# A change to a kernel

A Trainium2 kernel in Tile. Each change is traced through the code before it is run; then its result is given, and at the end why.

## The inputs

From the reference program:

~~~python
kernel_name = 'mk_conv_preact_d4_conv_nhwc256_4b056c'
~~~

The reference program's inputs, by name, type and shape:

~~~text
x: float32 [16, 64, 64, 256]
L0_conv_embeddings: float32 [256, 1024]
L1_conv_Wf: float32 [256, 32]
L1_conv_bf: float32 [32]
L1_conv_Wg: float32 [256, 32]
L1_conv_bg: float32 [32]
L1_conv_Wh: float32 [256, 256]
L1_conv_bh: float32 [256]
L2_conv_w1: float32 [256]
L2_conv_b1: float32 [1]
L2_conv_w2: float32 [256]
L2_conv_b2: float32 [1]
L2_conv_w3: float32 [256]
L2_conv_b3: float32 [1]
L3_conv_w_qkv: float32 [256, 384]
L3_conv_w_out: float32 [128, 256]
L3_conv_b_out: float32 [256]
L3_conv_gamma: float32 [256]
L3_conv_beta: float32 [256]
~~~

## The kernel

This version passes the check below.

~~~python
import heapq
from contextlib import ExitStack
import concourse.bass as bass
import concourse.tile as tile
from concourse import bass_isa, mybir
from concourse._compat import with_exitstack
from concourse.masks import make_identity
F32 = mybir.dt.float32
BF16 = mybir.dt.bfloat16
U32 = mybir.dt.uint32
AF = mybir.ActivationFunctionType
ALU = mybir.AluOpType
AX = mybir.AxisListType
P = 128
C = 256
NK = C // P
TOK = 4096
NT = TOK // P
CH = 4
NCHUNK = NT // CH
CW = CH * P
G = 32
GC = C // G
ROW = 64
CODES = 1024
CK = 32
HEADS = 4
DH = 32
URGENT = 3000
LAGR = 0.03
LAG2 = 0.2
LAG3 = 0.68
@with_exitstack
def kernel_body(
    ctx: ExitStack,
    tc: tile.TileContext,
    x, xT, emb, emb_rows, wf, bf, wg, bg, wh, bh,
    w1, b1, w2, b2, w3, b3,
    w_qkv, w_out, b_out, gamma, beta,
    out,
):
    nc = tc.nc
    nb = x.shape[0]
    ctx.enter_context(nc.allow_non_contiguous_dma(reason="small weight vectors"))
    const = ctx.enter_context(tc.tile_pool(name="const", bufs=1))
    xa = ctx.enter_context(tc.tile_pool(name="xa", bufs=8))
    xb = ctx.enter_context(tc.tile_pool(name="xb", bufs=5))
    s1p = ctx.enter_context(tc.tile_pool(name="s1p", bufs=2))
    s2p = ctx.enter_context(tc.tile_pool(name="s2p", bufs=1))
    s3p = ctx.enter_context(tc.tile_pool(name="s3p", bufs=2))
    wts = ctx.enter_context(tc.tile_pool(name="wts", bufs=1))
    small = ctx.enter_context(tc.tile_pool(name="small", bufs=2))
    dram = ctx.enter_context(tc.tile_pool(name="dram", bufs=2, space=bass.MemoryType.DRAM))
    ps_m = ctx.enter_context(tc.tile_pool(name="ps_m", bufs=4, space=bass.MemoryType.PSUM))
    ps_w = ctx.enter_context(tc.tile_pool(name="ps_w", bufs=2, space=bass.MemoryType.PSUM))
    def bank(name):
        return ps_m.tile([P, 512], F32, tag="pm", name=name)
    def wide(name):
        return ps_w.tile([P, 1024], F32, tag="pw", name=name)
    ident = const.tile([P, P], F32, name="ident")
    make_identity(nc, ident)
    def blocks(name, size, value):
        t = const.tile([P, P], F32, name=name)
        nc.gpsimd.memset(t, value)
        v = t.rearrange("p (g c) -> p g c", c=size)
        n = P // size
        nc.gpsimd.affine_select(
            out=v, in_=v, compare_op=ALU.is_ge, fill=0.0, base=0,
            pattern=[[-size, n], [0, size]], channel_multiplier=1,
        )
        nc.gpsimd.affine_select(
            out=v, in_=v, compare_op=ALU.is_ge, fill=0.0, base=size - 1,
            pattern=[[size, n], [0, size]], channel_multiplier=-1,
        )
        return t
    gmat = blocks("gmat", GC, 1.0 / GC)
    ngmat = const.tile([P, P], F32, name="ngmat")
    nc.vector.tensor_scalar(ngmat, gmat, -1.0, None, ALU.mult)
    dmat = const.tile([P, P], F32, name="dmat")
    nc.vector.tensor_tensor(dmat, ident, gmat, ALU.subtract)
    hmask = blocks("hmask", DH, 1.0)
    neg_mat = s1p.tile([P, P], F32, tag="t4", name="neg_mat", bufs=5)
    nc.vector.memset(neg_mat, -1.0)
    neg32 = const.tile([P, 32], F32, name="neg32")
    nc.vector.memset(neg32, -1.0)
    half = const.tile([P, 1], F32, name="half")
    nc.vector.memset(half, 0.5)
    mhalf = const.tile([P, 4], F32, name="mhalf")
    nc.vector.memset(mhalf, -0.5)
    eps5 = const.tile([P, 1], F32, name="eps5")
    nc.vector.memset(eps5, 1e-5)
    PARTS = 3
    ones3 = const.tile([P, P], BF16, name="ones3")
    nc.gpsimd.memset(ones3, 0.0)
    nc.gpsimd.memset(ones3[0:PARTS, :], 1.0)
    below = const.tile([P, PARTS - 1], F32, name="below")
    nc.gpsimd.memset(below, 1.0)
    nc.gpsimd.affine_select(
        out=below, in_=below, compare_op=ALU.is_ge, fill=0.0, base=-1,
        pattern=[[-1, PARTS - 1]], channel_multiplier=1,
    )
    def row_tile(name):
        t = const.tile([P, 2, C], BF16, name=name)
        nc.gpsimd.memset(t, 0.0)
        return t
    h_row, qv_row, x_row = row_tile("h_row"), row_tile("qv_row"), row_tile("x_row")
    def put_row(dst, v, weight, tag, plus=None):
        v3 = small.tile([P, NK, PARTS], F32, tag="v3", name=f"v3_{tag}")
        nc.scalar.copy(v3, v.unsqueeze(2).to_broadcast([P, NK, PARTS]))
        pb = bank(f"prow_{tag}")
        weight(pb[:PARTS, :C], v3, plus)
        row = small.tile([PARTS, C], F32, tag="prow", name=f"row_{tag}", bufs=1)
        nc.scalar.copy(row, pb[:PARTS, :C])
        for n in range(PARTS - 1):
            top = small.tile([PARTS, C], BF16, tag="ptop", name=f"top_{tag}_{n}", bufs=1)
            nc.gpsimd.tensor_copy(top, row)
            off = small.tile([PARTS, C], F32, tag="poff", name=f"off_{tag}_{n}", bufs=1)
            nc.gpsimd.tensor_tensor(off, top, below[0:PARTS, n : n + 1].to_broadcast([PARTS, C]), ALU.mult)
            nc.gpsimd.tensor_tensor(row, row, off, ALU.subtract)
        nc.gpsimd.tensor_copy(dst[0:PARTS, :, :], row.unsqueeze(1).to_broadcast([PARTS, 2, C]))
    def by_weight(w):
        def make(out, v3, plus):
            for k in range(NK):
                nc.tensor.matmul(
                    out, lhsT=v3[:, k, :], rhs=w[:, k, :], start=(k == 0), stop=(plus is None and k == NK - 1),
                    skip_group_check=True,
                )
            for k in range(NK if plus is not None else 0):
                nc.tensor.matmul(
                    out[:, k * P : (k + 1) * P], lhsT=plus[:, k, :], rhs=ident, start=False, stop=(k == NK - 1),
                    skip_group_check=True,
                )
        return make
    def by_identity(out, v3, plus):
        for k in range(NK):
            nc.tensor.matmul(out[:, k * P : (k + 1) * P], lhsT=v3[:, k, :], rhs=ident, start=True, stop=True)
    e_raw = s2p.tile([P, NK, CODES], F32, tag="x0b", name="e_raw", bufs=2)
    nc.sync.dma_start(out=e_raw, in_=emb.rearrange("(k p) n -> p k n", p=P))
    e2 = const.tile([P, NK, CODES], F32, name="e2")
    nc.scalar.mul(e2, e_raw, 2.0)
    e_sq = s2p.tile([P, NK, CODES], F32, tag="x2b", name="e_sq", bufs=2)
    nc.vector.tensor_tensor(e_sq, e_raw, e_raw, ALU.mult)
    ne2 = const.tile([P, CODES], F32, name="ne2")
    for hf in range(2):
        pe = bank(f"pe_{hf}")
        for k in range(NK):
            nc.tensor.matmul(
                pe, lhsT=neg_mat, rhs=e_sq[:, k, hf * 512 : (hf + 1) * 512],
                start=(k == 0), stop=(k == NK - 1),
            )
        nc.scalar.copy(ne2[:, hf * 512 : (hf + 1) * 512], pe)
    def load_wfg(t):
        nc.sync.dma_start(out=t[:, :, 0:CK], in_=wf.rearrange("(k p) n -> p k n", p=P))
        nc.sync.dma_start(out=t[:, :, CK : 2 * CK], in_=wg.rearrange("(k p) n -> p k n", p=P))
    w_src = w_qkv.rearrange("(k p) (s n) -> p k s n", p=P, s=3)
    gam = s3p.tile([P, C], F32, tag="v2", name="gam", bufs=5)
    nc.scalar.dma_start(out=gam, in_=gamma.rearrange("(o n) -> o n", o=1).to_broadcast([P, C]))
    def centred(src, name):
        t = const.tile([P, 2, C], F32, name=name)
        nc.scalar.dma_start(out=t[:, 0, :], in_=src)
        m = small.tile([P, 1], F32, tag="cen", name=f"cen_{name}")
        nc.vector.tensor_reduce(m, t[:, 0, :], AX.X, ALU.add)
        nc.vector.tensor_scalar(m, m, -1.0 / C, None, ALU.mult)
        nc.vector.tensor_scalar(t[:, 0, :], t[:, 0, :], m, None, ALU.add)
        nc.vector.tensor_tensor(t[:, 1, :], t[:, 0, :], gam, ALU.mult)
        return t
    wo2 = centred(w_out, "wo2")
    bo2 = centred(b_out.rearrange("(o n) -> o n", o=1).to_broadcast([P, C]), "bo2")
    nc.vector.tensor_scalar(bo2, bo2, float(DH ** 0.5 / HEADS), None, ALU.mult)
    bfg = const.tile([P, 1], F32, name="bfg")
    for n, v in enumerate((bf, bf, bg, bg)):
        nc.scalar.dma_start(out=bfg[n * CK : (n + 1) * CK, :], in_=v.rearrange("(n o) -> n o", o=1))
    bh3 = const.tile([P, NK, PARTS], F32, name="bh3")
    for n in range(PARTS):
        nc.scalar.dma_start(out=bh3[:, :, n], in_=bh.rearrange("(k p) -> p k", p=P))
    one = const.tile([P, 1], F32, name="one")
    nc.vector.memset(one, 1.0)
    bet = const.tile([P, NK], F32, name="bet")
    nc.scalar.dma_start(out=bet, in_=beta.rearrange("(k p) -> p k", p=P))
    wrow_raw = const.tile([P, NK, 4], F32, name="wrow_raw")
    for n, w in enumerate((w1, w2, w3)):
        nc.scalar.dma_start(out=wrow_raw[:, :, n : n + 1], in_=w.rearrange("(k p o) -> p k o", p=P, o=1))
    wrow_n = const.tile([P, NK, P], F32, name="wrow_n")
    nc.vector.memset(wrow_n, 0.0)
    brow = const.tile([P, 1], F32, name="brow")
    nc.vector.memset(brow, 0.0)
    for n, bias in enumerate((b1, b2, b3)):
        for j in range(4):
            col = 32 * j + n
            nc.scalar.dma_start(out=brow[col : col + 1, :], in_=bias.rearrange("(n o) -> n o", o=1))
    attn = []
    for n in range(2):
        t = const.tile([P, CH, P], F32, name=f"attn_{n}")
        nc.vector.memset(t, 0.0)
        attn.append(t)
    m8s = []
    for n in range(4):
        t = const.tile([P, 8], F32, name=f"m8_{n}")
        nc.vector.memset(t, 3.0e38)
        m8s.append(t)
    def stats_tile(name):
        return small.tile([P, NK, NCHUNK, 6], F32, tag="gn_st", name=name, bufs=3)
    def chunk_stats(st, xt, ch):
        for k in range(NK):
            nc.vector.bn_stats(st[:, k, ch, :], xt[:, k, :])
    def gn_finish(st, kind, b):
        tag = f"{kind}_{b}"
        mv = small.tile([P, NK, 2], F32, tag="gn_mv", name=f"mv_{tag}")
        for k in range(NK):
            nc.vector.bn_aggr(mv[:, k, :], st[:, k, :, :].rearrange("p c s -> p (c s)"))
        mean = mv[:, :, 0]
        pg = bank(f"pg_{tag}")
        nc.tensor.matmul(pg[:, 0:NK], lhsT=dmat, rhs=mean, start=True, stop=True)
        nc.tensor.matmul(pg[:, NK : 2 * NK], lhsT=ngmat, rhs=mean, start=True, stop=True)
        d2 = small.tile([P, NK], F32, tag="gn_d", name=f"d_{tag}")
        nc.scalar.activation(d2, pg[:, 0:NK], AF.Square)
        pv = bank(f"pv_{tag}")
        nc.tensor.matmul(pv[:, 0:NK], lhsT=gmat, rhs=mv[:, :, 1], start=True, stop=False)
        nc.tensor.matmul(pv[:, 0:NK], lhsT=gmat, rhs=d2, start=False, stop=True)
        scale = small.tile([P, NK], F32, tag=f"gn_s{kind}", name=f"s_{tag}", bufs=3)
        nc.scalar.activation(scale, pv[:, 0:NK], AF.Identity, bias=eps5)
        nmean = small.tile([P, NK], F32, tag=f"gn_nm{kind}", name=f"nm_{tag}", bufs=3)
        nc.scalar.copy(nmean, pg[:, NK : 2 * NK])
        nc.gpsimd.tensor_tensor(scale, scale, mhalf[:, 0:NK], ALU.pow)
        nbias = small.tile([P, NK], F32, tag=f"gn_nb{kind}", name=f"nb_{tag}", bufs=3)
        nc.gpsimd.tensor_tensor(nbias, nmean, scale, ALU.mult)
        return scale, nmean, nbias
    def scaled(t, scale, engine):
        for k in range(NK):
            v = t[:, k]
            if engine is nc.scalar:
                nc.scalar.activation(v, v, AF.Copy, scale=scale[:, k : k + 1])
            else:
                engine.tensor_scalar(v, v, scale[:, k : k + 1], None, ALU.mult)
    norm0 = {}
    def stats0(b):
        tag = f"s0_{b}"
        st = stats_tile(f"st_{tag}")
        src = xT[b].rearrange("(k p) n -> p k n", p=P)
        for ch in range(NCHUNK):
            xt = xb.tile([P, NK, CW], F32, tag="xb", name=f"xs_{tag}_{ch}")
            nc.sync.dma_start(out=xt, in_=src[:, :, ch * CW : (ch + 1) * CW])
            chunk_stats(st, xt, ch)
            yield 1.5
        with tc.high_priority(offset=URGENT):
            norm0[b] = gn_finish(st, "n0", b)
        yield 2
    x2_d, norm2 = {}, {}
    def stage1(b):
        tag = f"s1_{b}"
        scale, _, nbias = norm0.pop(b)
        src = xT[b].rearrange("(k p) n -> p k n", p=P)
        tok = x[b].rearrange("(t p) c -> p t c", p=P)
        xt, xc, xn, nx2, pxt = {}, {}, {}, {}, {}
        def load(ch):
            xt[ch] = xa.tile([P, NK, CW], F32, tag="xa", name=f"xt_{tag}_{ch}")
            nc.sync.dma_start(out=xt[ch], in_=src[:, :, ch * CW : (ch + 1) * CW])
        def tokens(ch):
            xc[ch] = s1p.tile([P, CH, C], F32, tag="xc", name=f"xc_{tag}_{ch}")
            nc.sync.dma_start(out=xc[ch], in_=tok[:, ch * CH : (ch + 1) * CH, :])
        def norm(ch):
            xn[ch] = s1p.tile([P, NK, CW], F32, tag="xn", name=f"xn_{tag}_{ch}")
            sq = s1p.tile([P, NK, CW], F32, tag="t4", name=f"sq_{tag}_{ch}", bufs=5)
            for k in range(NK):
                nc.scalar.activation(
                    xn[ch][:, k, :], xt[ch][:, k, :], AF.Identity, bias=nbias[:, k : k + 1], scale=scale[:, k : k + 1]
                )
                nc.scalar.activation(
                    sq[:, k, :], xt[ch][:, k, :], AF.Square, bias=nbias[:, k : k + 1], scale=scale[:, k : k + 1]
                )
            px = bank(f"px_{tag}_{ch}")
            for t in range(CH):
                for k in range(NK):
                    nc.tensor.matmul(
                        px[32 * t : 32 * t + 32, :P], lhsT=neg32, rhs=sq[:, k, t * P : (t + 1) * P],
                        start=(k == 0), stop=(k == NK - 1),
                    )
            xrow = small.tile([P, P], F32, tag="xrow", name=f"xrow_{tag}_{ch}", bufs=1)
            nc.scalar.copy(xrow, px[:, :P])
            pxt[ch] = bank(f"pxt_{tag}_{ch}")
            nc.tensor.transpose(pxt[ch][:, :P], xrow, ident)
        def norm_rows(ch):
            px = pxt.pop(ch)
            nx2[ch] = small.tile([P, CH], F32, tag="x2", name=f"nx2_{tag}_{ch}")
            nc.vector.tensor_copy(nx2[ch], px[:, :P].rearrange("p (t n) -> p t n", n=32)[:, :, 0])
        st1 = stats_tile(f"st1_{tag}")
        def back(ch):
            for k in range(NK):
                pt = bank(f"pt_{tag}_{ch}_{k}")
                for t in range(CH):
                    nc.tensor.transpose(
                        pt[:, t * P : (t + 1) * P], xc[ch][:, t, k * P : (k + 1) * P], ident
                    )
                nc.scalar.copy(xt[ch][:, k, :], pt)
            chunk_stats(st1, xt[ch], ch)
        load(0)
        load(1)
        norm(0)
        norm_rows(0)
        tokens(0)
        wfg_n = wts.tile([P, NK, 2 * CK], F32, tag="wfg_n", name=f"wfg_{tag}")
        load_wfg(wfg_n)
        wh_n = wts.tile([P, NK, C], F32, tag="wh_n", name=f"wh_{tag}")
        nc.sync.dma_start(out=wh_n, in_=wh.rearrange("(k p) n -> p k n", p=P))
        yield 4
        for ch in range(NCHUNK):
            for t in range(CH):
                T = ch * CH + t
                nn = s1p.tile([P, CODES], F32, tag="t4", name=f"nn_{tag}_{T}", bufs=5)
                nc.scalar.activation(nn, ne2, AF.Identity, bias=nx2[ch][:, t : t + 1])
                pd = wide(f"pd_{tag}_{T}")
                for hf in range(2):
                    cols = slice(hf * 512, (hf + 1) * 512)
                    for k in range(NK):
                        nc.tensor.matmul(
                            pd[:, cols], lhsT=xn[ch][:, k, t * P : (t + 1) * P], rhs=e2[:, k, cols],
                            start=(k == 0), stop=(k == NK - 1),
                        )
                nd = s1p.tile([P, CODES], F32, tag="t4", name=f"nd_{tag}_{T}", bufs=5)
                m8 = m8s[T % 4]
                nc.vector.tensor_tensor_reduce(
                    out=nd, in0=pd, in1=nn, scale=1.0, scalar=-3.0e38, op0=ALU.add, op1=ALU.max,
                    accum_out=m8[:, 0:1],
                )
                i8 = small.tile([P, 8], U32, tag="i8", name=f"i8_{tag}_{T}", bufs=4)
                nc.vector.max_index(i8, m8, nd)
                nc.gpsimd.indirect_dma_start(
                    out=xc[ch][:, t, :], out_offset=None,
                    in_=emb_rows, in_offset=bass.IndirectOffsetOnAxis(ap=i8[:, 0:1], axis=0),
                    compute_op=ALU.add,
                )
                yield 4
                if t == 1:
                    if ch + 2 < NCHUNK:
                        load(ch + 2)
                    if ch + 1 < NCHUNK:
                        norm(ch + 1)
                        yield 2
                if t == 2:
                    if ch + 1 < NCHUNK:
                        norm_rows(ch + 1)
                    if ch > 0:
                        back(ch - 1)
                        yield 2
                    if ch + 1 < NCHUNK:
                        tokens(ch + 1)
        back(NCHUNK - 1)
        yield 3
        with tc.high_priority(offset=URGENT):
            scale, nmean, _ = gn_finish(st1, "n1", b)
            scaled(wfg_n, scale, nc.scalar)
            scaled(wh_n, scale, nc.vector)
            pb = bank(f"pb_{tag}")
            for n in range(4):
                for k in range(NK):
                    nc.tensor.matmul(
                        pb[n * CK : (n + 1) * CK, 0:1], lhsT=wfg_n[:, k, (n // 2) * CK : (n // 2 + 1) * CK],
                        rhs=nmean[:, k : k + 1], start=(k == 0), stop=(k == NK - 1),
                    )
            bfg_n = small.tile([P, 1], F32, tag="bfg_n", name=f"bfg_{tag}")
            nc.scalar.activation(bfg_n, pb[:, 0:1], AF.Identity, bias=bfg)
            put_row(h_row, nmean, by_weight(wh_n), f"h_{tag}", plus=bh3)
        yield 5
        hs = {}
        st2 = stats_tile(f"st2_{tag}")
        def attend(ch):
            X = xt[ch]
            pfg = bank(f"pfg_{tag}_{ch}")
            HW = CW // 2
            for k in range(NK):
                for n in range(4):
                    nc.tensor.matmul(
                        pfg[n * CK : (n + 1) * CK, :HW], lhsT=wfg_n[:, k, (n // 2) * CK : (n // 2 + 1) * CK],
                        rhs=X[:, k, (n % 2) * HW : (n % 2 + 1) * HW], start=(k == 0), stop=(k == NK - 1),
                    )
            fg = s1p.tile([2 * CK, 2, HW], F32, tag="t4", name=f"fg_{tag}_{ch}", bufs=5)
            for n in range(2):
                part = slice(2 * n * CK, 2 * (n + 1) * CK)
                nc.scalar.activation(fg[:, n, :], pfg[part, :HW], AF.Identity, bias=bfg_n[part, :])
            ph = wide(f"ph_{tag}_{ch}").rearrange("p (t c) -> p t c", c=C)
            for t in range(CH):
                for k in range(NK):
                    nc.tensor.matmul(
                        ph[:, t, :], lhsT=X[:, k, t * P : (t + 1) * P], rhs=wh_n[:, k, :],
                        start=(t % 2 == 0 and k == 0), stop=False, skip_group_check=True,
                    )
                if t % 2 == 1:
                    nc.tensor.matmul(
                        ph[:, t - 1 : t + 1, :], lhsT=ones3, rhs=h_row, start=False, stop=True, skip_group_check=True
                    )
            hs[ch] = s1p.tile([P, CH, C], F32, tag="xn", name=f"h_{tag}_{ch}")
            nc.scalar.copy(hs[ch], ph)
            at = attn[ch % 2]
            for n in range(2):
                psc = bank(f"psc_{tag}_{ch}_{n}").rearrange("p (t i) -> p t i", i=P)
                part = slice(n * CK, (n + 1) * CK)
                for t in range(2):
                    cols = slice(t * P, (t + 1) * P)
                    nc.tensor.matmul(psc[:, t, :], lhsT=fg[part, 1, cols], rhs=fg[part, 0, cols], start=True, stop=True)
                for r in range(2):
                    rows = slice(r * ROW, (r + 1) * ROW)
                    nc.scalar.activation(at[rows, 2 * n : 2 * n + 2, rows], psc[rows, 0:2, rows], AF.Tanh, scale=0.5)
            for r in range(2):
                rows = slice(r * ROW, (r + 1) * ROW)
                nc.scalar.activation(at[rows, :, rows], at[rows, :, rows], AF.Identity, scale=0.5, bias=half[rows, :])
        x2_d[b] = []
        def mix(ch):
            at = attn[ch % 2]
            po = wide(f"po_{tag}_{ch}").rearrange("p (k n) -> p k n", k=NK)
            for t in range(CH):
                for k in range(NK):
                    nc.tensor.matmul(
                        po[:, k, t * P : (t + 1) * P], lhsT=hs[ch][:, t, k * P : (k + 1) * P], rhs=at[:, t, :],
                        start=True, stop=True,
                    )
            nc.vector.tensor_tensor(xt[ch], po, xt[ch], ALU.add)
            chunk_stats(st2, xt[ch], ch)
            d = dram.tile([P, NK, CW], F32, tag=f"x2_{ch}", name=f"x2_{tag}_{ch}", bufs=4)
            nc.sync.dma_start(out=d, in_=xt[ch])
            x2_d[b].append(d)
        attend(0)
        yield 6
        for ch in range(NCHUNK):
            if ch + 1 < NCHUNK:
                attend(ch + 1)
                yield 6
            mix(ch)
            yield 4
        with tc.high_priority(offset=URGENT):
            norm2[b] = gn_finish(st2, "n2", b)
        yield 2
    gates_d, rows_d = {}, {}
    def rows2(b):
        tag = f"r2_{b}"
        scale, nmean, _ = norm2[b]
        with tc.high_priority(offset=URGENT):
            pb = bank(f"pbr_{tag}")
            for k in range(NK):
                nc.scalar.activation(
                    wrow_n[:, k, :].rearrange("p (j n) -> p j n", n=32)[:, :, 0:3],
                    wrow_raw[:, k : k + 1, 0:3].to_broadcast([P, 4, 3]), AF.Copy, scale=scale[:, k : k + 1],
                )
            for k in range(NK):
                nc.tensor.matmul(
                    pb[:, 0:1], lhsT=wrow_n[:, k, :], rhs=nmean[:, k : k + 1], start=(k == 0), stop=(k == NK - 1)
                )
            brow_n = small.tile([P, 1], F32, tag="brow_n", name=f"brow_{tag}")
            nc.scalar.activation(brow_n, pb[:, 0:1], AF.Identity, bias=brow)
        x01 = small.tile([P, NT, 2], F32, tag="x01", name=f"x01_{tag}", bufs=3)
        rd = dram.tile([3, 2, 4, CW], F32, tag="rows", name=f"rows_{tag}", bufs=3)
        for h in range(2):
            pr = bank(f"pr_{tag}_{h}")
            for j in range(4):
                xt = xb.tile([P, NK, CW], F32, tag="xb", name=f"xr_{tag}_{h}_{j}")
                nc.sync.dma_start(out=xt, in_=x2_d[b][4 * h + j])
                part = slice(32 * j, 32 * j + 32)
                for k in range(NK):
                    nc.tensor.matmul(
                        pr[part, :], lhsT=wrow_n[:, k, part], rhs=xt[:, k, :], start=(k == 0), stop=(k == NK - 1)
                    )
            rows = s1p.tile([P, CW], F32, tag="t4", name=f"rows_{tag}_{h}", bufs=5)
            nc.scalar.activation(rows, pr, AF.Identity, bias=brow_n)
            for n in range(3):
                for j in range(4):
                    nc.sync.dma_start(out=rd[n : n + 1, h, j, :], in_=rows[32 * j + n : 32 * j + n + 1, :])
            pt = bank(f"prt_{tag}_{h}")
            for t in range(CH):
                nc.tensor.transpose(pt[:, t * P : (t + 1) * P], rows[:, t * P : (t + 1) * P], ident)
            nc.vector.tensor_copy(
                x01[:, 16 * h : 16 * h + 16, :].rearrange("p (j t) n -> p j t n", t=CH),
                pt.rearrange("p (t j n) -> p j t n", j=4, n=32)[:, :, :, 0:2],
            )
            yield 4
        rows_d[b] = x01, rd
    def stage2(b):
        tag = f"s2_{b}"
        HT = TOK // 2
        x01, rd = rows_d.pop(b)
        ext = small.tile([P, 2], F32, tag="ext", name=f"ext_{tag}", bufs=1)
        nc.vector.tensor_reduce(ext[:, 0:1], x01[:, :, 0], AX.X, ALU.max)
        nc.vector.tensor_reduce(ext[:, 1:2], x01[:, :, 0], AX.X, ALU.min, negate=True)
        ab = small.tile([P, 2], F32, tag="ab", name=f"ab_{tag}", bufs=1)
        nc.gpsimd.partition_all_reduce(ab, ext, P, bass_isa.ReduceOp.max)
        nmax = small.tile([P, NT], F32, tag="nmax", name=f"nmax_{tag}", bufs=1)
        nc.vector.tensor_scalar(nmax, x01[:, :, 1], ab[:, 0:1], -1.0, ALU.mult, ALU.mult)
        nc.vector.scalar_tensor_tensor(nmax, x01[:, :, 1], ab[:, 1:2], nmax, op0=ALU.mult, op1=ALU.min)
        den = small.tile([P, 2, NT], F32, tag="den", name=f"den_{tag}", bufs=1)
        num = small.tile([P, 2, NT], F32, tag="num", name=f"num_{tag}", bufs=1)
        halves = []
        for h in range(2):
            x0b = s2p.tile([P, HT], F32, tag="x0b", name=f"x0b_{tag}_{h}", bufs=2)
            x2b = s2p.tile([P, HT], F32, tag="x2b", name=f"x2b_{tag}_{h}", bufs=2)
            for dst, n in ((x0b, 0), (x2b, 2)):
                nc.sync.dma_start(
                    out=dst, in_=rd[n : n + 1, h, :, :].rearrange("o j n -> o (j n)").to_broadcast([P, HT])
                )
            halves.append((x0b, x2b))
        yield 2
        for h, (x0b, x2b) in enumerate(halves):
            for T in range(NT):
                ex = s2p.tile([P, HT], F32, tag="ex", name=f"ex_{tag}_{h}_{T}", bufs=2)
                nc.scalar.activation(
                    ex, x0b, AF.Exp, bias=nmax[:, T : T + 1], scale=x01[:, T, 1:2], accum_out=den[:, h, T : T + 1]
                )
                nc.vector.tensor_tensor_reduce(
                    out=ex, in0=ex, in1=x2b, scale=1.0, scalar=0.0, op0=ALU.mult, op1=ALU.add,
                    accum_out=num[:, h, T : T + 1],
                )
                yield 2.4
        gate = small.tile([P, NT], F32, tag="gate", name=f"gate_{tag}", bufs=1)
        nc.vector.tensor_tensor(gate, den[:, 0, :], den[:, 1, :], ALU.add)
        nc.vector.reciprocal(gate, gate)
        nsum = small.tile([P, NT], F32, tag="nsum", name=f"nsum_{tag}", bufs=1)
        nc.vector.tensor_tensor(nsum, num[:, 0, :], num[:, 1, :], ALU.add)
        nc.vector.tensor_tensor(gate, gate, nsum, ALU.mult)
        nc.scalar.activation(gate, gate, AF.Exp, scale=-1.0)
        nc.vector.tensor_scalar(gate, gate, 1.0, None, ALU.add)
        nc.vector.reciprocal(gate, gate)
        pg = bank(f"pgt_{tag}")
        nc.tensor.transpose(pg[:NT, :P], gate, ident)
        grow = small.tile([NT, P], F32, tag="grow", name=f"grow_{tag}")
        nc.vector.tensor_copy(grow, pg[:NT, :P])
        gd = dram.tile([NT, P], F32, tag="gate", name=f"gd_{tag}")
        nc.sync.dma_start(out=gd, in_=grow)
        gates_d[b] = gd
        yield 4
    def stage3(b):
        tag = f"s3_{b}"
        dst = out[b].rearrange("(t p) c -> p t c", p=P)
        scale, nmean, _ = norm2.pop(b)
        gd, x2 = gates_d.pop(b), x2_d.pop(b)
        st3 = stats_tile(f"st3_{tag}")
        x3 = []
        wk_n = wts.tile([P, NK, P], F32, tag="wk_n", name=f"wk_{tag}")
        nc.sync.dma_start(out=wk_n, in_=w_src[:, :, 1, :])
        wqv_n = wts.tile([P, NK, 2 * P], F32, tag="wqv_n", name=f"wqv_{tag}")
        nc.sync.dma_start(out=wqv_n[:, :, 0:P], in_=w_src[:, :, 0, :])
        nc.sync.dma_start(out=wqv_n[:, :, P:], in_=w_src[:, :, 2, :])
        xm = small.tile([P, NK], F32, tag="xm", name=f"xm_{tag}")
        nc.gpsimd.tensor_tensor(xm, bet, nmean, ALU.subtract)
        put_row(x_row, xm, by_identity, f"x_{tag}")
        for ch in range(NCHUNK):
            xt = xb.tile([P, NK, CW], F32, tag="xb", name=f"xg_{tag}_{ch}")
            nc.sync.dma_start(out=xt, in_=x2[ch])
            gb = s3p.tile([P, CW], F32, tag="gb", name=f"gb_{tag}_{ch}")
            nc.sync.dma_start(
                out=gb,
                in_=gd[ch * CH : (ch + 1) * CH, :].rearrange("t p -> (t p)").rearrange("(o n) -> o n", o=1)
                .to_broadcast([P, CW]),
            )
            u = s3p.tile([P, NK, CW], F32, tag="u4", name=f"u_{tag}_{ch}")
            for k in range(NK):
                nc.scalar.activation(u[:, k, :], gb, AF.Identity, bias=one, scale=scale[:, k : k + 1])
                nc.vector.scalar_tensor_tensor(
                    xt[:, k, :], xt[:, k, :], nmean[:, k : k + 1], u[:, k, :], op0=ALU.add, op1=ALU.mult
                )
            chunk_stats(st3, xt, ch)
            d = dram.tile([P, NK, CW], F32, tag=f"x3_{ch}", name=f"x3_{tag}_{ch}")
            nc.sync.dma_start(out=d, in_=xt)
            x3.append(d)
            yield 4
        with tc.high_priority(offset=URGENT):
            scale, nmean, _ = gn_finish(st3, "n3", b)
            scaled(wk_n, scale, nc.scalar)
            scaled(wqv_n, scale, nc.vector)
            put_row(qv_row, nmean, by_weight(wqv_n), f"qv_{tag}")
        yield 4
        nkm = small.tile([P, NCHUNK], F32, tag="nkm", name=f"nkm_{tag}")
        ks = small.tile([P, NCHUNK], F32, tag="ks", name=f"ks_{tag}")
        al = small.tile([P, NCHUNK], F32, tag="al", name=f"al_{tag}")
        ksum = small.tile([P, 1], F32, tag="ksum", name=f"ksum_{tag}")
        ctxa = wts.tile([P, P], F32, tag="ctxa", name=f"ctx_{tag}")
        qvs, qTs = {}, []
        def queries(ch):
            qv = qvs.pop(ch)
            pq = bank(f"pq_{tag}_{ch}")
            for t in range(CH):
                nc.tensor.transpose(pq[:, t * P : (t + 1) * P], qv[:, t, 0, :], ident)
            qT = s3p.tile([P, CW], F32, tag="v2", name=f"qT_{tag}_{ch}", bufs=5)
            nc.scalar.activation(qT, pq, AF.Copy, scale=float(DH ** -0.5))
            qd_ = dram.tile([P, CW], F32, tag=f"qT_{ch}", name=f"qd_{tag}_{ch}")
            nc.sync.dma_start(out=qd_, in_=qT)
            qTs.append(qd_)
        for ch in range(NCHUNK):
            xt = xb.tile([P, NK, CW], F32, tag="xb", name=f"xk_{tag}_{ch}")
            nc.sync.dma_start(out=xt, in_=x3[ch])
            pk = bank(f"pk_{tag}_{ch}")
            for k in range(NK):
                nc.tensor.matmul(pk, lhsT=wk_n[:, k, :], rhs=xt[:, k, :], start=(k == 0), stop=(k == NK - 1))
            now = nkm[:, ch : ch + 1]
            nc.vector.tensor_reduce(now, pk, AX.X, ALU.max, negate=True)
            if ch > 0:
                last = nkm[:, ch - 1 : ch]
                nc.gpsimd.tensor_scalar(now, now, last, None, ALU.min)
                nc.scalar.activation(al[:, ch : ch + 1], last, AF.Exp, scale=-1.0, bias=now)
            kx = s3p.tile([P, CW], F32, tag="v2", name=f"kx_{tag}_{ch}", bufs=5)
            nc.scalar.activation(kx, pk, AF.Exp, bias=now, accum_out=ks[:, ch : ch + 1])
            if ch > 0:
                nc.gpsimd.tensor_tensor(ksum, ksum, al[:, ch : ch + 1], ALU.mult)
                nc.gpsimd.tensor_tensor(ksum, ksum, ks[:, ch : ch + 1], ALU.add)
            else:
                nc.gpsimd.tensor_copy(ksum, ks[:, 0:1])
            qv = s3p.tile([P, CH, 2, P], F32, tag="u4", name=f"qv_{tag}_{ch}")
            qvs[ch] = qv
            for pr in range(CH // 2):
                pqv = bank(f"pqv_{tag}_{ch}_{pr}").rearrange("p (j n) -> p j n", j=2)
                for j in range(2):
                    t = 2 * pr + j
                    for k in range(NK):
                        nc.tensor.matmul(
                            pqv[:, j, :], lhsT=xt[:, k, t * P : (t + 1) * P], rhs=wqv_n[:, k, :],
                            start=(j == 0 and k == 0), stop=False, skip_group_check=True,
                        )
                nc.tensor.matmul(pqv, lhsT=ones3, rhs=qv_row, start=False, stop=True, skip_group_check=True)
                nc.scalar.copy(qv[:, 2 * pr : 2 * pr + 2, :, :].rearrange("p j s n -> p j (s n)"), pqv)
            pkt = bank(f"pkt_{tag}_{ch}")
            for t in range(CH):
                nc.tensor.transpose(pkt[:, t * P : (t + 1) * P], kx[:, t * P : (t + 1) * P], ident)
            ek = s3p.tile([P, CH, P], F32, tag="v2", name=f"ek_{tag}_{ch}", bufs=5)
            nc.scalar.copy(ek.rearrange("p t d -> p (t d)"), pkt)
            yield 5
            if ch > 0:
                queries(ch - 1)
            q4 = qv[:, :, 0, :].rearrange("p t (h d) -> p t h d", d=DH)
            qm = small.tile([P, CH, HEADS], F32, tag="qm", name=f"qm_{tag}_{ch}")
            nc.vector.tensor_reduce(qm, q4, AX.X, ALU.max)
            nc.gpsimd.tensor_tensor(q4, q4, qm.unsqueeze(3).to_broadcast([P, CH, HEADS, DH]), ALU.subtract)
            nc.scalar.activation(qv[:, :, 0, :], qv[:, :, 0, :], AF.Exp)
            qd = small.tile([P, CH, HEADS], F32, tag="qd", name=f"qd_{tag}_{ch}")
            nc.vector.tensor_reduce(qd, q4, AX.X, ALU.add)
            nc.vector.reciprocal(qd, qd)
            nc.gpsimd.tensor_tensor(q4, q4, qd.unsqueeze(3).to_broadcast([P, CH, HEADS, DH]), ALU.mult)
            pc = bank(f"pc_{tag}_{ch}")
            for t in range(CH):
                nc.tensor.matmul(pc[:, :P], lhsT=ek[:, t, :], rhs=qv[:, t, 1, :], start=(t == 0), stop=(t == CH - 1))
            if ch > 0:
                nc.vector.scalar_tensor_tensor(
                    ctxa, ctxa, al[:, ch : ch + 1], pc[:, :P], op0=ALU.mult, op1=ALU.add
                )
            else:
                nc.vector.tensor_copy(ctxa, pc[:, :P])
            yield 5
        queries(NCHUNK - 1)
        rk = small.tile([P, 1], F32, tag="rk", name=f"rk_{tag}")
        nc.vector.reciprocal(rk, ksum)
        with tc.high_priority(offset=URGENT):
            pt = bank(f"pct_{tag}")
            nc.tensor.transpose(pt[:, :P], ctxa, ident)
            ctx_bd = wts.tile([P, P], F32, tag="ctx_bd", name=f"ctxbd_{tag}")
            nc.vector.tensor_tensor(ctx_bd, pt[:, :P], hmask, ALU.mult)
            pw = bank(f"pw_{tag}")
            nc.tensor.matmul(pw, lhsT=ctx_bd, rhs=wo2, start=True, stop=True)
            wctx = wts.tile([P, 2, C], F32, tag="wctx", name=f"wctx_{tag}")
            nc.vector.scalar_tensor_tensor(
                wctx, pw.rearrange("p (s c) -> p s c", s=2), rk, bo2, op0=ALU.mult, op1=ALU.add
            )
        yield 4
        for ch in range(NCHUNK):
            xt = xb.tile([P, NK, CW], F32, tag="xb", name=f"xo_{tag}_{ch}")
            nc.sync.dma_start(out=xt, in_=x3[ch])
            qT = s3p.tile([P, CW], F32, tag="qo", name=f"qo_{tag}_{ch}")
            nc.sync.dma_start(out=qT, in_=qTs[ch])
            y = s3p.tile([P, CH, C], F32, tag="u4", name=f"y_{tag}_{ch}")
            for pr in range(2):
                ss = small.tile([P, 2], F32, tag="ln_ss", name=f"lss_{tag}_{ch}_{pr}")
                pos = []
                for j in range(2):
                    t = 2 * pr + j
                    po = bank(f"po_{tag}_{ch}_{t}").rearrange("p (s c) -> p s c", s=2)
                    nc.tensor.matmul(po, lhsT=qT[:, t * P : (t + 1) * P], rhs=wctx, start=True, stop=True)
                    nc.scalar.activation(po[:, 0, :], po[:, 0, :], AF.Square, accum_out=ss[:, j : j + 1])
                    pos.append(po)
                rs = small.tile([P, 2], F32, tag="ln_rs", name=f"lrs_{tag}_{ch}_{pr}")
                nc.gpsimd.tensor_scalar(rs, ss, 1.0 / C, 1e-3, ALU.mult, ALU.add)
                nc.gpsimd.tensor_tensor(rs, rs, mhalf[:, 0:2], ALU.pow)
                px = bank(f"pxo_{tag}_{ch}_{pr}").rearrange("p (j c) -> p j c", c=C)
                for j in range(2):
                    t = 2 * pr + j
                    for k in range(NK):
                        nc.tensor.matmul(
                            px[:, j, k * P : (k + 1) * P], lhsT=xt[:, k, t * P : (t + 1) * P], rhs=ident,
                            is_transpose=True, start=(j == 0 and k == 0), stop=False, skip_group_check=True,
                        )
                nc.tensor.matmul(px, lhsT=ones3, rhs=x_row, start=False, stop=True, skip_group_check=True)
                xs = s3p.tile([P, 2, C], F32, tag="v2", name=f"xs_{tag}_{ch}_{pr}", bufs=5)
                nc.scalar.copy(xs, px)
                for j in range(2):
                    t = 2 * pr + j
                    nc.vector.scalar_tensor_tensor(
                        y[:, t, :], pos[j][:, 1, :], rs[:, j : j + 1], xs[:, j, :], op0=ALU.mult, op1=ALU.add
                    )
                yield 3
            nc.sync.dma_start(out=dst[:, ch * CH : (ch + 1) * CH, :], in_=y)
    tasks = []
    for b in range(nb):
        if b > 0:
            tasks.append((b - 0.6, 0.3, stats0(b), 14))
        tasks.append((b, 1.0, stage1(b), 263))
        tasks.append((b + 1 + LAGR, 0.1, rows2(b), 8))
        tasks.append((b + 1 + LAG2, 1.0, stage2(b), 160))
        tasks.append((b + 2 + LAG3, 1.0, stage3(b), 170))
    for _ in stats0(0):
        pass
    queue = [(start, n) for n, (start, _, _, _) in enumerate(tasks)]
    heapq.heapify(queue)
    while queue:
        now, n = heapq.heappop(queue)
        _, length, gen, total = tasks[n]
        step = next(gen, None)
        if step is not None:
            heapq.heappush(queue, (now + length * step / total, n))
def kernel(
    x, L0_conv_embeddings, L1_conv_Wf, L1_conv_bf, L1_conv_Wg, L1_conv_bg, L1_conv_Wh, L1_conv_bh,
    L2_conv_w1, L2_conv_b1, L2_conv_w2, L2_conv_b2, L2_conv_w3, L2_conv_b3,
    L3_conv_w_qkv, L3_conv_w_out, L3_conv_b_out, L3_conv_gamma, L3_conv_beta,
):
    import numpy as np
    import concourse.bacc as bacc
    from concourse.bass_utils import run_bass_kernel_spmd
    x = np.asarray(x)
    emb = np.asarray(L0_conv_embeddings)
    given = [
        ("x", x.reshape(x.shape[0], TOK, C)),
        ("xT", x.reshape(x.shape[0], TOK, C).transpose(0, 2, 1)),
        ("emb", emb),
        ("emb_rows", emb.T),
        ("wf", L1_conv_Wf), ("bf", L1_conv_bf), ("wg", L1_conv_Wg), ("bg", L1_conv_bg),
        ("wh", L1_conv_Wh), ("bh", L1_conv_bh),
        ("w1", L2_conv_w1), ("b1", L2_conv_b1), ("w2", L2_conv_w2), ("b2", L2_conv_b2),
        ("w3", L2_conv_w3), ("b3", L2_conv_b3),
        ("w_qkv", L3_conv_w_qkv), ("w_out", L3_conv_w_out), ("b_out", L3_conv_b_out),
        ("gamma", L3_conv_gamma), ("beta", L3_conv_beta),
    ]
    nc = bacc.Bacc("TRN2", target_bir_lowering=False, num_devices=1)
    arrays, args = {}, []
    for name, a in given:
        a = np.ascontiguousarray(a)
        arrays[f"in_{name}"] = a
        args.append(nc.dram_tensor(f"in_{name}", a.shape, mybir.dt.from_np(a.dtype), kind="ExternalInput").ap())
    o = nc.dram_tensor("out_0", (x.shape[0], TOK, C), F32, kind="ExternalOutput").ap()
    with tile.TileContext(nc) as tc:
        kernel_body(tc, *args, o)
    r = run_bass_kernel_spmd(nc, [arrays], core_ids=[0])
    return r.results[0]["out_0"].reshape(x.shape)
~~~

## The check

Each version is built for the chip and then run in the instruction-level simulator with its race detector on. The run must end, and the outputs must be finite and agree with the reference within bounds. A version can fail by a data race, a semaphore race, a deadlock, NaN or inf, wrong values, a read of memory that it has not written, or a refusal by the build. The simulator fills memory that was never written with NaN and refuses most reads of bytes that still belong to an earlier tile. Tile gives a tile its slot at its first write; tiles of one tag take their slots in the order in which the code first writes them, while other ready work may be reordered; a deadlock over slots is found when the kernel is built. The race detector takes semaphore waits and drains, with what follows from them, as order. Queue order serves between TensorE's matmuls and transposes, except in the row-tile case below; on another engine it does not order a compute instruction's write after an earlier compute instruction's read, whatever the distance. It also counts as data races, when nothing orders them, two engines on one PSUM bank and 32-partition quadrant, reads included; two matmuls from different row tiles of one tiling mode into one bank and quadrant; and two Pool instructions in which different Q7 cores both read or both write the same 16 partitions, the cores being counted from each operand's start partition. A wait on an engine's compute instruction covers its earlier compute instructions. Most reads of SBUF or PSUM bytes last written under another tensor's name are refused, padding included.

## Change 1, to the kernel above

~~~diff
--- before.py
+++ after.py
@@ -27,9 +27,10 @@
 HEADS = 4
 DH = 32
 URGENT = 3000
+LAG1, LEN1 = 0.06, 0.6
 LAGR = 0.03
-LAG2 = 0.2
-LAG3 = 0.68
+LAG2 = 0.17
+LAG3 = 0.06
 @with_exitstack
 def kernel_body(
     ctx: ExitStack,
@@ -43,7 +44,8 @@
     nb = x.shape[0]
     ctx.enter_context(nc.allow_non_contiguous_dma(reason="small weight vectors"))
     const = ctx.enter_context(tc.tile_pool(name="const", bufs=1))
-    xa = ctx.enter_context(tc.tile_pool(name="xa", bufs=8))
+    xa = ctx.enter_context(tc.tile_pool(name="xa", bufs=3))
+    xm = ctx.enter_context(tc.tile_pool(name="xm", bufs=3))
     xb = ctx.enter_context(tc.tile_pool(name="xb", bufs=5))
     s1p = ctx.enter_context(tc.tile_pool(name="s1p", bufs=2))
     s2p = ctx.enter_context(tc.tile_pool(name="s2p", bufs=1))
@@ -245,7 +247,7 @@
         with tc.high_priority(offset=URGENT):
             norm0[b] = gn_finish(st, "n0", b)
         yield 2
-    x2_d, norm2 = {}, {}
+    x1_d, norm1 = {}, {}
     def stage1(b):
         tag = f"s1_{b}"
         scale, _, nbias = norm0.pop(b)
@@ -284,6 +286,7 @@
             nx2[ch] = small.tile([P, CH], F32, tag="x2", name=f"nx2_{tag}_{ch}")
             nc.vector.tensor_copy(nx2[ch], px[:, :P].rearrange("p (t n) -> p t n", n=32)[:, :, 0])
         st1 = stats_tile(f"st1_{tag}")
+        x1_d[b] = []
         def back(ch):
             for k in range(NK):
                 pt = bank(f"pt_{tag}_{ch}_{k}")
@@ -293,15 +296,14 @@
                     )
                 nc.scalar.copy(xt[ch][:, k, :], pt)
             chunk_stats(st1, xt[ch], ch)
+            d = dram.tile([P, NK, CW], F32, tag=f"x1_{ch}", name=f"x1_{tag}_{ch}")
+            nc.sync.dma_start(out=d, in_=xt.pop(ch))
+            x1_d[b].append(d)
         load(0)
         load(1)
         norm(0)
         norm_rows(0)
         tokens(0)
-        wfg_n = wts.tile([P, NK, 2 * CK], F32, tag="wfg_n", name=f"wfg_{tag}")
-        load_wfg(wfg_n)
-        wh_n = wts.tile([P, NK, C], F32, tag="wh_n", name=f"wh_{tag}")
-        nc.sync.dma_start(out=wh_n, in_=wh.rearrange("(k p) n -> p k n", p=P))
         yield 4
         for ch in range(NCHUNK):
             for t in range(CH):
@@ -331,8 +333,6 @@
                 )
                 yield 4
                 if t == 1:
-                    if ch + 2 < NCHUNK:
-                        load(ch + 2)
                     if ch + 1 < NCHUNK:
                         norm(ch + 1)
                         yield 2
@@ -344,10 +344,28 @@
                         yield 2
                     if ch + 1 < NCHUNK:
                         tokens(ch + 1)
+                    if ch + 2 < NCHUNK:
+                        load(ch + 2)
         back(NCHUNK - 1)
+        with tc.high_priority(offset=URGENT):
+            norm1[b] = gn_finish(st1, "n1", b)
         yield 3
+    x2_d, norm2 = {}, {}
+    def layer1(b):
+        tag = f"l1_{b}"
+        scale, nmean, _ = norm1.pop(b)
+        x1 = x1_d.pop(b)
+        wfg_n = wts.tile([P, NK, 2 * CK], F32, tag="wfg_n", name=f"wfg_{tag}")
+        load_wfg(wfg_n)
+        wh_n = wts.tile([P, NK, C], F32, tag="wh_n", name=f"wh_{tag}")
+        nc.sync.dma_start(out=wh_n, in_=wh.rearrange("(k p) n -> p k n", p=P))
+        xt = {}
+        def load(ch):
+            xt[ch] = xm.tile([P, NK, CW], F32, tag="xm", name=f"xt_{tag}_{ch}")
+            nc.sync.dma_start(out=xt[ch], in_=x1[ch])
+        load(0)
+        load(1)
         with tc.high_priority(offset=URGENT):
-            scale, nmean, _ = gn_finish(st1, "n1", b)
             scaled(wfg_n, scale, nc.scalar)
             scaled(wh_n, scale, nc.vector)
             pb = bank(f"pb_{tag}")
@@ -388,7 +406,7 @@
                     nc.tensor.matmul(
                         ph[:, t - 1 : t + 1, :], lhsT=ones3, rhs=h_row, start=False, stop=True, skip_group_check=True
                     )
-            hs[ch] = s1p.tile([P, CH, C], F32, tag="xn", name=f"h_{tag}_{ch}")
+            hs[ch] = s1p.tile([P, CH, C], F32, tag="h", name=f"h_{tag}_{ch}")
             nc.scalar.copy(hs[ch], ph)
             at = attn[ch % 2]
             for n in range(2):
@@ -418,6 +436,8 @@
             d = dram.tile([P, NK, CW], F32, tag=f"x2_{ch}", name=f"x2_{tag}_{ch}", bufs=4)
             nc.sync.dma_start(out=d, in_=xt[ch])
             x2_d[b].append(d)
+            if ch + 2 < NCHUNK:
+                load(ch + 2)
         attend(0)
         yield 6
         for ch in range(NCHUNK):
@@ -693,12 +713,17 @@
             nc.sync.dma_start(out=dst[:, ch * CH : (ch + 1) * CH, :], in_=y)
     tasks = []
     for b in range(nb):
+        last = b == nb - 1
         if b > 0:
-            tasks.append((b - 0.6, 0.3, stats0(b), 14))
-        tasks.append((b, 1.0, stage1(b), 263))
-        tasks.append((b + 1 + LAGR, 0.1, rows2(b), 8))
-        tasks.append((b + 1 + LAG2, 1.0, stage2(b), 160))
-        tasks.append((b + 2 + LAG3, 1.0, stage3(b), 170))
+            tasks.append((b - 0.7, 0.5, stats0(b), 14))
+        tasks.append((b, 1.0, stage1(b), 160))
+        tasks.append((b + 1 + LAG1, 0.35 if last else LEN1, layer1(b), 90))
+        at = b + 1 + LAG1 + (0.35 if last else LEN1)
+        tasks.append((at + LAGR, 0.1, rows2(b), 8))
+        at = b + 1 + LAG1 + LEN1 + LAG2
+        tasks.append((at, 0.6 if last else 1.0, stage2(b), 160))
+        at += (0.6 if last else 1.0) + LAG3
+        tasks.append((at, 0.5 if last else 1.0, stage3(b), 170))
     for _ in stats0(0):
         pass
     queue = [(start, n) for n, (start, _, _, _) in enumerate(tasks)]
~~~

### Trace

1. The diff, in order.
- Constants: `LAG1, LEN1 = 0.06, 0.6`, `LAG2 = 0.17`, `LAG3 = 0.06`.
- Pools: `xa` drops from 8 to 3 buffers; a new pool `xm` has 3.
- `stage1` ends after the quantiser. `back` stores each chunk to DRAM tag `x1_{ch}` (2 buffers) and pops `xt`.
- The weight loads move out of `stage1`, and `load(ch + 2)` moves behind `tokens(ch + 1)`. `gn_finish(st1, "n1", b)` goes into `norm1`.
- A new generator `layer1` reloads chunks through `xm`; `hs` takes tag `h`, and `mix` loads chunk ch + 2.
- The task list gets new starts, with shorter lengths for the last batch.

2. Space. A `[P, 2, 512]` F32 tile takes 4096 bytes per partition. `xa` goes from 8 to 3 tiles, `xm` adds 3, and `h` adds 2 in `s1p`: 32 KiB becomes 12 + 12 + 8 = 32 KiB. Net growth is zero.

3. Names. Does `xm = small.tile(...)` in `stage3` hide the pool? It is local to that function, and `layer1` reads the outer `xm`. `last` and `at` in the task loop are likewise apart from the locals in `stage3` and `attend`. This closes.

4. `xa` with 3 slots. Chunks 0 and 1 are loaded first; at ch = 0, t = 2, chunk 2 takes the third slot. At ch = 1, `back(0)` stores and pops chunk 0, then `load(3)` takes its slot. At ch = 5, `back(4)` precedes `load(7)`. Each load comes after the store that frees its slot, so there is no cycle.

5. `xm` with 3 slots. `attend(0)`, `attend(1)`, `mix(0)`, then `load(2)` while chunk 1 is live; the third slot is free. `load(ch + 2)` always precedes `attend(ch + 2)`. The DRAM tile `x1_{ch}` is written by `back` under the same name that `layer1` reads. This closes.

6. Batch boundary of `stage1`. Its yields sum to 4 + 128 + 14 + 14 + 3 = 163 against 160, so `back(7)` is traced at b + 1.0, level with the next batch's first step. Is a swap harmful? The next `load(0)` and `load(1)` need chunks 5 and 6 released, and `back(5)` and `back(6)` are already traced. `norm0[b + 1]` is set near b + 0.8. Either order is served.

7. `gn_st`, 3 buffers, in fractions of a batch: `st2` lives .17 to .66, `st1` .22 to 1.0, `stats0` .3 to .8, `st3` .89 to 1.09. At most three are live.

8. Now the schedule of `stage3`. With B the last batch, batch B-1 starts at (B-1) + 1 + .06 + .6 + .17 + 1.0 + .06 = B + 1.89 with length 1.0. Batch B starts at B + 1.83 + .6 + .06 = B + 2.49 with length 0.5. Batch B-1 runs until about B + 2.88, so the two generators overlap. Before the change, starts were exactly 1.0 apart with length 1.0, and the sum of yields, 32 + 4 + 80 + 4 + 48 = 168, stayed under 170.

9. What do they share? First `x_row`, a const tile. Batch B's first step runs `put_row(x_row, xm, by_identity, ...)` at B + 2.49, when batch B-1 has passed 102 units. Batch B-1 reads it by `rhs=x_row` in its third pass, units 120 to 165. Its output would take batch B's `bet - nmean`. That is a value fault, its size depending on how far the group means differ.

10. `qv_row`: batch B writes it at 32 units, B + 2.584, when batch B-1 is at 118; its last `rhs=qv_row` was traced at 106. This one escapes narrowly.

11. `wts` has one slot per tag. `wk_n` of batch B is requested at B + 2.49, while batch B-1 still reads its own at chunk 7 (106 units, B + 2.5135). The load waits for those reads; batch B's first pass never touches `wk_n`, and `scaled(wk_n, ...)` is traced at B + 2.584. No instruction that batch B-1 needs stands behind it through this tag.

12. `wctx`, also one slot. Batch B writes it at 116 units: B + 2.49 + 116 × .5 / 170 = B + 2.831. Batch B-1 is then at 160 units. Its remaining third-pass steps are chunk 7, pr 0 at 162 units (B + 2.843) and pr 1 at 165 units (B + 2.8606). Both issue `nc.tensor.matmul(po, lhsT=..., rhs=wctx, ...)` on the old `wctx`. So the new `wctx` can get its slot only after batch B-1's `po` matmuls for t = 2 and 3 of chunk 7.

13. Is this only a delay? Batch B goes on: its first third-pass step is at 120 units, B + 2.843, and its second at 123 units, B + 2.8518. These call `bank("po_...")` with tag `pm`, and the first write of each such bank is a matmul with `rhs=wctx`, the new one. Both are traced before batch B-1's step at B + 2.8606, which asks for `po_7_2` and `po_7_3` from the same tag `pm`.

14. The cycle. Tiles of one tag are first written in code order, so batch B-1's `po_7_2` comes after batch B's `po_0_0`. `po_0_0` waits for the new `wctx`. The new `wctx` waits for the release of the old. That release waits for the matmul into `po_7_2`. The tie at B + 2.843 does not alter it: 2.843 and 2.8518 both lie below 2.8606. `high_priority` around the `wctx` block moves priority, not the release it needs. The four banks of `pm` are no help, since the order itself blocks.

15. Does this need more than one batch? With one batch there is no earlier `stage3` and no overlap. The printed input lines state a batch count of 16; the staggered task list and four-deep `x2_{ch}` also point to several.

16. Weighing. The storage, slots and order of the split `stage1`/`layer1` hold. The compressed last `stage3` overlaps the one before it. That gives a slot cycle through `wctx` and `pm`, met at build time, and behind it a stale-row fault through `x_row` that would appear only in a run. The forecast is a deadlock over slots, with wrong values second.

Verdict before the run: it deadlocks (chance of passing: 6 in 100).

### Result

The version deadlocked.

~~~text
DeadlockException: Deadlock detected!
Tile qv_s3_15_3_41583 (needed by I-41590, InstTensorCopy from kernel.py::635) is waiting for a slot of tag 'u4' of pool 's3p' (bufs=2); all of that tag's slots are held by qv_s3_15_2_41500, y_s3_14_2_41527.
Tile xk_s3_15_6_41854 (needed by I-41855, InstDMACopy from kernel.py::606) is waiting for a slot of tag 'xb' of pool 'xb' (bufs=5); all of that tag's slots are held by xk_s3_15_4_41674, xk_s3_15_5_41777, xo_s3_14_2_41523, xo_s3_14_3_41649, xo_s3_14_4_41752.
Tile pxo_s3_14_2_1_41615 (needed by I-41616, InstMatmult from kernel.py::700) is waiting for a slot of tag 'pm' of pool 'ps_m' (bufs=4); all of that tag's slots are held by po_s3_14_2_2_41606, po_s3_14_2_3_41609, pqv_s3_15_3_0_41584, pqv_s3_15_3_1_41591.
Tile qo_s3_14_5_41891 (needed by I-41892, InstDMACopy from kernel.py::682) is waiting for a slot of tag 'qo' of pool 's3p' (bufs=2); all of that tag's slots are held by qo_s3_14_3_41651, qo_s3_14_4_41754.
If the tiles on a line above must be live at the same time, raise bufs= for their tag or give some of them another tag.
  line 766, in kernel: with tile.TileContext(nc) as tc:
~~~

## Trying a fix

The message closes a cycle over `u4` and `pm`, not the `wctx` cycle of steps 12 to 14. `qv_s3_15_3` needs `u4`, held by `qv_s3_15_2`, which waits for the later `queries(2)`, and `y_s3_14_2`, which waits for `pxo_s3_14_2_1`. That needs `pm`, held by two `po` banks it must finish with and two `pqv_s3_15_3` banks whose copy writes `qv_s3_15_3`. Both steps fall at B + 2.684: 1.89 + 135/170 and 2.49 + 66 × .5/170. The line `at += (0.6 if last else 1.0) + LAG3` set it off. A repair can keep two `stage3` generators apart. More `u4` buffers would leave the `wctx` cycle and the overwritten `x_row`, so the start is the place; the other generators do not overlap their predecessors.

~~~diff
--- before.py
+++ after.py
@@ -723,5 +723,5 @@
         at = b + 1 + LAG1 + LEN1 + LAG2
         tasks.append((at, 0.6 if last else 1.0, stage2(b), 160))
-        at += (0.6 if last else 1.0) + LAG3
+        at += 1.0 + LAG3
         tasks.append((at, 0.5 if last else 1.0, stage3(b), 170))
     for _ in stats0(0):
~~~

The last `stage3` now starts at B + 2.89, while its predecessor ends at 1.89 + 168/170, about B + 2.878. That removes the overlap behind the `u4`, `wctx` and `x_row` faults. The margin is thin but positive. The third pass takes three `pm` banks and `pxt` one across a yield, four in all; `gn_st` stays at three. Space is unchanged. A fault in the new `layer1` that the deadlock hid is the main remaining risk. Chance of passing: 85 in 100.

The patched version passed the check.

The pass confirms that separating the last two `stage3` generators clears the deadlock; the `wctx` cycle and `x_row` were not tested alone, and the patched version was not run on a chip. The patch cures the fault, giving up the overlap and the last `stage3`'s earlier start, but keeping its 0.5 length. "the other generators do not overlap their predecessors" is too strong for `stage1`: its yields sum to 163 against 160, so its last instructions are traced level with the next batch's first step, as step 6 says. No other place needs mending.

## Why change 1 failed

The deciding rule, from the check's text and the message, is that tiles of one tag are first written in code order and a slot frees only after its tile's last use. Two interleaved generators can then each hold what the other needs. The `xb` and `qo` lines appear to be queues behind the cycle. Before the change, equal lengths of 1.0 and starts 1.0 apart protected `stage3`.

On a chip. The build stops while the instructions are being ordered, so no program exists and nothing reaches a chip.

The trace in hindsight. The predicted outcome came by a partly wrong cause: step 8 found the decisive overlap, but steps 12 to 14 close the cycle through `wctx`, at the end of batch 14's output pass, while the build stopped far earlier. The `wctx` cycle was not run. The trace never counted `u4`.

Step 7 is false in three times: "`st2` lives .17 to .66" should end near .627 (85 of 90 units), "`stats0` .3 to .8" near .729 (12 of 14), and "`st3` .89 to 1.09" near 1.078 (32 of 170). Step 6's "near b + 0.8" is likewise b + 0.729. The three-live count still holds.

The message agrees with step 15: batches 14 and 15 exist. The second fault, `x_row` in step 9, was not run; the patched version lacks it, since batch 15's `stage3` starts at 17.89, after batch 14's last read at 17.861.

To carry over. When a change shortens or shifts one instance of a staged generator, compute the start and end of neighbouring instances. If they overlap, count the live tiles of every tag they share, step by step, beginning with the earliest overlap, and ask what each holder still needs before it frees its slot. Check also the fixed tiles that both write.
